# A change to a kernel

A Trainium2 kernel in raw Bass. Each change is traced through the code before it is run; then its result is given, and at the end why.

## The inputs

From the reference program:

~~~python
kernel_name = 'mk_adj_ffn_d2_adj_r2_054f98'
~~~

The reference program's inputs, by name, type and shape:

~~~text
x: float32 [64, 128, 128]
adj: int32 [64, 128, 128]
L0_gnn_W: float32 [128, 128]
L0_gnn_a: float32 [256]
L0_ffn_router_w1: float32 [128, 64]
L0_ffn_router_b1: float32 [64]
L0_ffn_router_w2: float32 [64, 6]
L0_ffn_router_b2: float32 [6]
L0_ffn_expert_w1: float32 [6, 128, 128]
L0_ffn_expert_b1: float32 [6, 128]
L0_ffn_expert_w2: float32 [6, 128, 128]
L0_ffn_expert_b2: float32 [6, 128]
L0_ffn_expert_w3: float32 [6, 128, 128]
L0_ffn_expert_b3: float32 [6, 128]
L1_gnn_W: float32 [128, 128]
L1_gnn_a: float32 [256, 1]
L1_ffn_Wr: float32 [128, 8]
L1_ffn_br: float32 [8]
L1_ffn_W1: float32 [8, 128, 256]
L1_ffn_b1: float32 [8, 256]
L1_ffn_W2: float32 [8, 256, 128]
L1_ffn_b2: float32 [8, 128]
L1_ffn_gamma: float32 [128]
L1_ffn_beta: float32 [128]
~~~

## The kernel

This version passes the check below. Parts that the changes do not touch are left out, as marked.

~~~python
import concourse.bass as bass
from concourse import mybir
F32 = mybir.dt.float32
F32R = mybir.dt.float32r
BF16 = mybir.dt.bfloat16
I32 = mybir.dt.int32
U32 = mybir.dt.uint32
ALU = mybir.AluOpType
ACT = mybir.ActivationFunctionType
AX = mybir.AxisListType.X
P = 128
NG = 64
GG = 4
N = NG // GG
GW = GG * P
E0 = 6
RH = 64
E1 = 8
# ... lines 19 to 25 left out
CAPACITY = float(-(-NG * P * 5 // (4 * E1)))
# ... lines 27 to 33 left out
LEAD = {"norm0": 3, "attn0": 2, "route": 1, "experts": 0, "attn1": -1, "pool": -2}
# ... lines 35 to 45 left out
def norm_stage(nc, name):
# ... lines 47 to 55 left out
    st["shift"] = nc.alloc_sbuf_tensor(name + "_shift", [P, GG], F32)
    st["shift0"] = nc.alloc_sbuf_tensor(name + "_shift0", [P, GG], F32)
    st["rstd_ready"] = nc.alloc_semaphore(name + "_rstd_ready")
    st["shift_step"] = nc.alloc_semaphore(name + "_shift_step")
# ... lines 60 to 62 left out
def norm_measure(st, v, src, g, moments_used):
    for t in range(GG):
        last = v.bn_stats(st["stats"][:, t, :], src(t))
# ... lines 66 to 70 left out
        last = v.bn_aggr(st["mv"][:, t, :], st["stats"][:, t, :])
# ... lines 72 to 78 left out
def norm_shift(st, p, minus_one, g):
    p.wait_ge(st["rstd_ready"], g + 1)
    p.tensor_tensor(st["shift0"][:, :], st["mv"][:, :, 0], st["rstd"][:, :], ALU.mult).then_inc(st["shift_step"], 1)
    p.wait_ge(st["shift_step"], 2 * g + 1)
    p.tensor_tensor(st["shift"][:, :], st["shift0"][:, :], minus_one[:, :], ALU.mult)\
        .then_inc(st["shift_step"], 1)
def norm_apply_act(st, a, dst, src, g):
    a.wait_ge(st["shift_step"], 2 * g + 2)
    for t in range(GG):
        last = a.activation(dst(t), src(t), ACT.Identity, bias=st["shift"][:, t:t + 1],
                            scale=st["rstd"][:, t:t + 1])
    last.then_inc(st["xn_ready"], 1)
def norm_apply(st, v, dst, src, g):
    v.wait_ge(st["rstd_ready"], g + 1)
    for t in range(GG):
        last = v.tensor_scalar(dst(t), src(t), st["mv"][:, t, 0:1], st["rstd"][:, t:t + 1],
                               ALU.subtract, ALU.mult)
    last.then_inc(st["xn_ready"], 1)
def attn_stage(nc, name, bank, parts):
# ... lines 98 to 100 left out
    def sem(what):
        return nc.alloc_semaphore(name + "_" + what)
    st["norm"] = norm_stage(nc, name)
    st["bank"] = bank
# ... lines 105 to 112 left out
    st["src"] = sb("src", P, BF16)
# ... lines 114 to 145 left out
def part_of(st, q):
    return st["src"][:, :].rearrange("p (w t k) -> p t w k", w=2, t=GG)[:, :, :, q]
def attn_pe_transpose_x(st, pe, ident, src, g, source_ready, value):
    pe.wait_ge(source_ready, value)
    need(pe, st["y_ready"], g)
    for t in range(GG):
        last = pe.transpose(st["bank"][:, t * P:(t + 1) * P], src[:, t * P:(t + 1) * P], ident[:, :])
# ... lines 153 to 156 left out
        last = pe.matmul(st["part"](t)[:, 0:WIDE], st["xT"][:, t * P:(t + 1) * P], st["wc"][:, :],
                         start=True, stop=True, skip_group_check=True)
    last.then_inc(st["wh_done"], 1)
def attn_pe_rows(st, pe, identb, g):
    pe.wait_ge(st["split_step"], 4 * g + 4)
    pe.transpose(st["bank"].bitcast(BF16)[:, 0:P], st["src"][:, :], identb[:, :]).then_inc(st["rows_done"], 1)
def attn_pe_scores(st, pe, identb, mask, spread, g):
    pe.wait_ge(st["rows_ready"], g + 1)
    pe.matmul(st["bank"][:, :], identb[:, :], mask[:, cols(g)], start=True, stop=False, skip_group_check=True)
    pe.matmul(st["bank"][:, :], st["rows"][:, :], spread[:, 0, :, :].rearrange("p t d -> p (t d)"), start=False,
              stop=False, skip_group_check=True)
    for t in range(GG):
        last = pe.matmul(st["bank"][:, t * P:(t + 1) * P], spread[:, 1, t, :], st["rows"][:, :], start=False,
                         stop=True, skip_group_check=True)
    last.then_inc(st["z_done"], 1)
def attn_pe_transpose_probs(st, pe, ident, g):
    pe.wait_ge(st["pr_ready"], g + 1)
    for t in range(GG):
        last = pe.transpose(st["bank"][:, t * P:(t + 1) * P], st["pr"][:, t * P:(t + 1) * P], ident[:, :])
# ... lines 176 to 180 left out
        last = pe.matmul(st["part"](t)[:, 0:P + 1], st["prT"][:, s], st["wh"][:, t, 0:P + 1],
                         start=True, stop=True, skip_group_check=True)
    last.then_inc(st["agg_done"], 1)
def attn_act_xT(st, a, g):
    a.wait_ge(st["xT_done"], g + 1)
    need(a, st["wh_done"], g)
    a.activation(st["xT"][:, :], st["bank"][:, :], ACT.Copy).then_inc(st["xT_ready"], 1)
def attn_act_rows(st, a, g):
    a.wait_ge(st["rows_done"], g + 1)
    need(a, st["z_done"], g)
    a.activation(st["rows"][:, :], st["bank"].bitcast(BF16)[:, 0:P], ACT.Copy).then_inc(st["rows_ready"], 1)
def attn_act_z(st, a, g):
    a.wait_ge(st["z_done"], g + 1)
    need(a, st["elu_ready"], g)
    a.activation(st["lk"][:, :], st["bank"][:, :], ACT.Copy).then_inc(st["z_ready"], 1)
def attn_act_exp(st, a, g):
# ... lines 197 to 199 left out
    for t in range(GG):
        s = slice(t * P, (t + 1) * P)
        last = a.activation(st["pr"][:, s], st["lk"][:, s], ACT.Exp, bias=st["nm"][:, t:t + 1])
    last.then_inc(st["pr_ready"], 1)
def attn_act_prT(st, a, g):
    a.wait_ge(st["prT_done"], g + 1)
    need(a, st["x_ready"], g)
    a.activation(st["prT"][:, :], st["bank"][:, :], ACT.Copy).then_inc(st["prT_ready"], 1)
def attn_act_elu(st, a, g):
    a.wait_ge(st["y_ready"], g + 1)
    a.activation(st["lk"][:, :], st["y"][:, :], ACT.Exp).then_inc(st["yexp_ready"], 1)
    a.wait_ge(st["yexp_ready"], g + 1)
    a.activation(st["lk"][:, :], st["lk"][:, :], ACT.Relu, bias=1.0, scale=-1.0).then_inc(st["yneg_ready"], 1)
def attn_dve_wh(st, v, g):
# ... lines 214 to 217 left out
    v.tensor_tensor(st["wh"][:, :, 1:P + 3], st["parts"][:, :, 0:WIDE],
                    st["norm"]["rstd"][:, :].unsqueeze(2).broadcast_to([P, GG, WIDE]), ALU.mult)\
        .then_inc(st["wh_ready"], 1)
def attn_dve_max(st, v, g):
    v.wait_ge(st["z_ready"], g + 1)
    v.scalar_tensor_tensor(st["lk"][:, :], st["lk"][:, :], SLOPE, st["lk"][:, :], ALU.mult, ALU.max)\
# ... lines 224 to 226 left out
    v.tensor_reduce(st["nm"][:, :], tiles(st["lk"][:, :]), AX, ALU.max, negate=True).then_inc(st["nm_ready"], 1)
def attn_dve_y(st, v, g):
    v.wait_ge(st["agg_done"], g + 1)
    v.reciprocal(st["rsum"][:, :], st["parts"][:, :, 0]).then_inc(st["rsum_ready"], 1)
    v.wait_ge(st["rsum_ready"], g + 1)
    v.tensor_tensor(tiles(st["y"][:, :]), st["parts"][:, :, 1:P + 1], per_tile(st["rsum"][:, :]), ALU.mult)\
        .then_inc(st["y_ready"], 1)
def attn_dve_elu(st, v, g):
    v.wait_ge(st["yneg_ready"], g + 1)
    v.scalar_tensor_tensor(st["prT"][:, :], st["lk"][:, :], -1.0, st["y"][:, :], ALU.mult, ALU.max)\
        .then_inc(st["elu_ready"], 1)
def attn_pool_split(st, p, zero, g):
    p.wait_ge(st["wh_ready"], g + 1)
    need(p, st["rows_done"], g)
    p.tensor_tensor(part_of(st, 0), scores_of(st), zero[:, :, :], ALU.add).then_inc(st["split_step"], 1)
    p.wait_ge(st["split_step"], 4 * g + 1)
    p.tensor_tensor(st["rest"][:, :, :], scores_of(st), part_of(st, 0), ALU.subtract).then_inc(st["split_step"], 1)
    p.wait_ge(st["split_step"], 4 * g + 2)
    p.tensor_tensor(part_of(st, 1), st["rest"][:, :, :], zero[:, :, :], ALU.add).then_inc(st["split_step"], 1)
    p.wait_ge(st["split_step"], 4 * g + 3)
    p.tensor_tensor(part_of(st, 2), st["rest"][:, :, :], part_of(st, 1), ALU.subtract).then_inc(st["split_step"], 1)
def attn_pool_residual(st, p, x, src, const_ready, g):
    settle(p, const_ready)
    p.wait_ge(st["elu_ready"], g + 1)
    p.tensor_tensor(x[:, cols(g)], src, st["prT"][:, :], ALU.add).then_inc(st["x_ready"], 1)
def build(nc, A, out):
    def sb(name, shape, dt=F32):
        return nc.alloc_sbuf_tensor(name, shape, dt)
    def sem(name):
        return nc.alloc_semaphore(name)
    bank = [nc.alloc_psum_tensor("bank%d" % b, [P, GW], F32)[:, :] for b in range(4)]
    wide = nc.alloc_psum_tensor("wide", [P, 4 * GW], F32)
    bank += [wide[:, b * GW:(b + 1) * GW] for b in range(4)]
    b_h2, b_h1, b_out, b_pool, b_at0, b_parts, b_at1, b_misc = bank
# ... lines 261 to 263 left out
    x = sb("x", [P, NG * P])
    shift3 = sb("shift3", [P, NG])
    rstd3 = sb("rstd3", [P, NG])
    xnT3 = sb("xnT3", [P, NG * P])
    xin = sb("xin", [P, 2, GW])
    xe = sb("xe", [P, 2, GW])
    mask = sb("mask", [P, NG * P], BF16)
    adj_in = sb("adj_in", [P, 2, GW], I32)
    ident = sb("ident", [P, P])
    identb = sb("identb", [P, P], BF16)
    ones = sb("ones", [P, P])
# ... lines 275 to 280 left out
    zero = sb("zero", [P, GG, 2])
    at0 = attn_stage(nc, "at0", b_at0, at0_parts)
    at1 = attn_stage(nc, "at1", b_at1, at1_parts)
    rn = norm_stage(nc, "route")
    pn = norm_stage(nc, "pool")
    r_xn = sb("r_xn", [P, GW])
    p_xn = sb("p_xn", [P, GW])
# ... lines 288 to 328 left out
    W2 = sb("W2", [P, E1, FF])
    msum = sb("msum", [P, NG])
    wr = sb("wr", [P, E1])
    br = sb("br", [NG, E1])
    gamma = sb("gamma", [P, P])
    beta = sb("beta", [P, P])
    hd = sb("hd", [NG, 12, E1])
    top8 = sb("top8", [NG, 8])
    top8i = sb("top8i", [NG, 8], U32)
    pairs = sb("pairs", [NG, 4])
    diag = sb("diag", [NG, 4, NG])
    gw = sb("gw", [P, 2 * NG])
    gidx = sb("gidx", [P, 2 * NG], I32)
    fn = norm_stage(nc, "final")
    brsrc = sb("brsrc", [E1 * FC + E1, P])
    brpart = sb("brpart", [E1 * FC + E1, 3, P], BF16)
    brrest = sb("brrest", [E1 * FC + E1, P])
    b1row = sb("b1row", [P, E1, FC * P], BF16)
    b2row = sb("b2row", [P, E1, P], BF16)
# ... lines 348 to 350 left out
    br_dram = nc.dram_tensor("br_scratch", (3, (E1 * FC + E1) * P), BF16).ap()
    hid = [at0["lk"], at0["pr"], p_xn, w2[:, 0:GG, :].rearrange("p a d -> p (a d)")]
    up_bank = [bank[0], bank[1], bank[4], bank[5]]
    down_bank = [[bank[2], bank[3]], [bank[6], bank[7]]]
# ... lines 355 to 400 left out
    p_xnT_done = sem("p_xnT_done")
    xnT3_ready = sem("xnT3_ready")
    res_normed = sem("res_normed")
    head_pe = sem("head_pe")
    head_act = sem("head_act")
    head_dve = sem("head_dve")
    head_diag = sem("head_diag")
    gw_ready = sem("gw_ready")
# ... lines 409 to 426 left out
    def rounds(eng, body):
        for i in range(-3, 3):
            body(i, i)
        with eng.Fori(3, N - 4, 2) as i:
            body(i, 3)
            body(i + 1, 4)
        for i in range(N - 3, N + 2):
            body(i, i)
    def chosen(engine, first, count):
        return nc.values_load_multi_w_load_instructions(
            gidx[0:1, bass.ds(first * 2, 2 * count)], engines=(engine,), min_val=0, max_val=E1 - 1,
            skip_runtime_bounds_check_because="clamped to these bounds where gidx is written")[1]
    def live(stage, i0, shift=0):
        return 0 <= i0 + LEAD[stage] + shift < N
    def last(i0):
        return i0 == N - 1 - LEAD["pool"]
    def newest(i, i0, stage):
        lead = LEAD[stage] + 1
        if isinstance(i, int):
            return max(0, min(i + lead, N))
        return i + lead
    with nc.Block() as block:
        @block.sync
        def _(sp):
            xg = A["x"].rearrange("(g t) p d -> g p t d", t=GG)
            ag = A["adj"].rearrange("(g t) p d -> g p t d", t=GG)
            def load_late():
# ... lines 454 to 456 left out
                sp.dma_start(brsrc[0:E1 * FC, :], A["L1_ffn_b1"].rearrange("e (c p) -> (e c) p", c=FC)).then_inc(late_loaded, 16)
                sp.dma_start(brsrc[E1 * FC:, :], A["L1_ffn_b2"]).then_inc(late_loaded, 16)
                sp.dma_start(wr[:, :], A["L1_ffn_Wr"]).then_inc(late_loaded, 16)
                sp.dma_start(br[:, :], A["L1_ffn_br"].partition_broadcast(NG)).then_inc(late_loaded, 16)
# ... lines 461 to 499 left out
            def body(i, i0):
                if i0 >= 2 - LEAD["norm0"] and live("norm0", i0):
                    load(i + 3, (i0 + 1) % 2)
                if live("route", i0):
# ... lines 504 to 509 left out
            cut = E1 * FC * P
# ... lines 511 to 523 left out
            with sp.Fori(2, N - 1, 2) as g:
# ... lines 525 to 527 left out
        def _(p):
            p.memset(b3[:, :], 0.0).then_inc(b3_zero, 1)
            p.memset(ident[:, :], 0.0).then_inc(const_step, 1)
# ... lines 531 to 533 left out
            for m in (ident, identb):
# ... lines 535 to 541 left out
            p.memset(ones[:, :], 1.0).then_inc(const_ready, 1)
            p.memset(zero[:, :, :], 0.0)
            p.memset(at0["wh"][:, :, 0:1], 1.0).then_inc(ones_ready, 1)
            p.memset(at1["wh"][:, :, 0:1], 1.0).then_inc(ones_ready, 1)
            p.memset(at0["src"][:, :], 0.0).then_inc(spread_step, 1)
            p.memset(at1["src"][:, :], 0.0).then_inc(spread_step, 1)
            p.memset(spread[:, :, :, :], 0.0).then_inc(spread_step, 1)
            for q in range(3):
                p.wait_ge(spread_step, 3 + q)
                p.affine_select(out=spread[:, :, :, :].rearrange("p w t d -> p (w t) d"),
                                in_=spread[:, :, :, :].rearrange("p w t d -> p (w t) d"),
                                compare_op=ALU.not_equal, fill=1.0, base=-q,
                                pattern=[[-16, 2 * GG], [0, P]], channel_multiplier=1).then_inc(spread_step, 1)
            def later_constants():
                p.memset(level[:, :, :], JUST_BELOW).then_inc(const_step, 1)
                p.memset(tilemark[:, :, :], 0.0).then_inc(const_step, 1)
                p.memset(wgt[:, :, :], 0.0).then_inc(const_step, 1)
                p.wait_ge(const_step, 6)
                p.affine_select(out=level[:, :, :], in_=level[:, :, :], compare_op=ALU.is_gt, fill=0.0, base=0,
                                pattern=[[1, E0], [-1, E0]], channel_multiplier=0).then_inc(level_ready, 1)
# ... lines 562 to 567 stand in the diff
            def body(i, i0):
                if live("attn0", i0):
# ... lines 570 to 578 stand in the diff
                    norm_root(pn, p, eps, minus_half, g, pn["xn_ready"])
                    norm_shift(pn, p, minus_one, g)
                    p.tensor_copy(rstd3[:, bass.ds(g * GG, GG)], pn["rstd"][:, :])
                    p.wait_ge(pn["shift_step"], 2 * g + 2)
                    p.tensor_copy(shift3[:, bass.ds(g * GG, GG)], pn["shift"][:, :])
                if live("norm0", i0):
# ... lines 585 to 592 stand in the diff
                if g0 > 1:
                    finish(g - 2, par)
                if g0 > 0:
                    norm_root(fn, p, eps, minus_half, g - 1, fn["xn_ready"])
                    norm_shift(fn, p, minus_one, g - 1)
                need(p, fin_ready, g - 1)
                p.tensor_tensor(tiles(xb[par][:, :]), tiles(x[:, cols(g)]),
                                beta[:, :].unsqueeze(1).broadcast_to([P, GG, P]), ALU.add).then_inc(xb_ready, 1)
            def finish(g, par):
                p.wait_ge(fn["xn_ready"], g + 1)
                p.tensor_tensor(tiles(sm[par][:, :]), tiles(sm[par][:, :]),
                                gamma[:, :].unsqueeze(1).broadcast_to([P, GG, P]), ALU.mult)\
                    .then_inc(scaled_ready, 1)
            for g in range(4):
                group(g, g, g % 2)
            with p.Fori(4, N - 1, 2) as g:
                group(g, 4, 0)
                group(g + 1, 5, 1)
            finish(N - 2, 0)
            norm_root(fn, p, eps, minus_half, N - 1, fn["xn_ready"])
            finish(N - 1, 1)
        @block.scalar
        def _(a):
            with nc.allow_non_contiguous_dma(reason="bias columns, once"):
# ... lines 617 to 633 left out
            def relu2(n, e):
                a.wait_ge(l2_done, n + 1)
                need(a, h2w_ready, n - 1)
                a.activation(h2[:, e % 2, :], b_h2[:, :], ACT.Relu, bias=b2[:, e:e + 1]).then_inc(h2_ready, 1)
            def relu1(n, e):
                a.wait_ge(l1_done, n + 1)
                a.activation(h1[:, e % 2, :], b_h1[:, :], ACT.Relu, bias=b1[:, e:e + 1]).then_inc(h1_ready, 1)
            def x_tile(g):
                return lambda t: x[:, bass.ds(g * GW + t * P, P)]
            def buf_tile(buf):
                return lambda t: buf[:, t * P:(t + 1) * P]
            def pooled(g):
                a.wait_ge(p_xnT_done, g + 1)
                for t in range(GG):
                    m = bass.ds(g * GG + t, 1)
                    last = a.activation(xnT3[:, bass.ds(g * GW + t * P, P)], b_pool[:, t * P:(t + 1) * P],
                                        ACT.Copy, accum_out=msum[:, m])
                last.then_inc(xnT3_ready, 1)
            def body(i, i0):
                run = live("experts", i0)
                if i0 == -LEAD["route"]:
                    a.wait_ge(small_loaded, SMALL)
                    a.wait_ge(split_step, 5)
                attn0, attn1, route, pool = (live(k, i0) for k in ("attn0", "attn1", "route", "pool"))
                n = i * E0
                if live("attn1", i0, -1):
# ... lines 660 to 663 left out
                if attn0:
                    attn_act_rows(at0, a, i + 2)
                if route:
# ... lines 667 to 669 left out
                    a.activation(xnTh[:, (i0 + 1) % 2, :], b_misc[:, :], ACT.Copy).then_inc(xnTh_ready, 1)
                if run:
                    relu2(n + 1, 1)
                if live("attn1", i0, -1):
                    attn_act_elu(at1, a, i - 2)
                if attn0:
# ... lines 676 to 678 left out
                if attn1:
# ... lines 680 to 682 left out
                if route:
# ... lines 684 to 686 left out
                    a.activation(rh[0:RH, :], b_misc[0:RH, :], ACT.Relu, bias=rb1[:, :]).then_inc(rh_ready, 1)
                if run:
                    relu1(n + 3, 3)
                if attn0:
                    attn_act_exp(at0, a, i + 2)
                if route:
                    a.wait_ge(route_step, ROUTE * (i + 1) + 2)
                    a.activation(pe0[:, :, :], lgd[:, :, :], ACT.Exp).then_inc(pe0_ready, 1)
                if run:
                    relu2(n + 3, 3)
                if attn0:
                    attn_act_prT(at0, a, i + 2)
                if run:
                    relu1(n + 4, 4)
                if attn1:
                    attn_act_rows(at1, a, i - 1)
# ... lines 703 to 709 stand in the diff
                    relu2(n + 4, 4)
                if attn0:
                    attn_act_elu(at0, a, i + 2)
                if run:
# ... lines 714 to 720 stand in the diff
                if run:
                    relu2(n + 5, 5)
                if live("experts", i0, 1):
# ... lines 724 to 739 stand in the diff
                a.activation(hid[t][:, :], up_bank[t][:, :], ACT.Gelu).then_inc(gelu_ready, 1)
            outg = out.rearrange("(g t) p d -> g p t d", t=GG)
            def store(g, par):
                settle(a, const_ready)
                a.wait_ge(fin_ready, g + 1)
                dst = outg[g] if isinstance(g, int) else outg[bass.ds(g, 1)].rearrange("a p t d -> p (a t) d")
                a.dma_start(dst, tiles(fin[par][:, :])).then_inc(stored[par], 16)
            def residual(g, par):
                need(a, sum_ready, g - 1)
                for q in range(GG):
                    m = bass.ds(g * GG + q, 1)
                    last = a.activation(res[par][:, q * P:(q + 1) * P], x_tile(g)(q), ACT.Identity,
                                        bias=shift3[:, m], scale=rstd3[:, m])
                last.then_inc(res_normed, 1)
            def group(g, g0, par):
                for t in range(GG):
# ... lines 756 to 758 left out
                    if t == 1 and g0 > 1:
                        norm_apply_act(fn, a, buf_tile(sm[par]), buf_tile(sm[par]), g - 2)
                    if t == 2 and g0 > 2:
# ... lines 762 to 764 left out
            with a.Fori(4, N - 1, 2) as g:
                group(g, 4, 0)
                group(g + 1, 5, 1)
            norm_apply_act(fn, a, buf_tile(sm[0]), buf_tile(sm[0]), N - 2)
            for g in range(N - 3, N):
                store(g, g % 2)
            for par in range(2):
                a.wait_ge(stored[par], 8 * N)
        @block.vector
        def _(v):
            for j, at in enumerate((at0, at1)):
                v.wait_ge(wT_done, j + 1)
                v.tensor_copy(at["wT"][:, :], at["bank"][:, 0:P]).then_inc(wT_ready, 1)
            for j, at in enumerate((at0, at1)):
                v.wait_ge(wa_done, 2)
                v.tensor_copy(at["w"][:, P:WIDE], b_misc[:, 2 * j:2 * j + 2]).then_inc(wa_ready, 1)
            for j, at in enumerate((at0, at1)):
                v.wait_ge(wc_done, j + 1)
                v.tensor_copy(at["wc"][:, :], at["bank"][:, 0:WIDE]).then_inc(wc_ready, 1)
            def split_w1():
# ... lines 785 to 790 left out
                v.tensor_tensor(w1l[:, :], raw, w1h[:, :].bitcast(F32), ALU.subtract).then_inc(split_step, 1)
                v.tensor_tensor(rw1l[:, :], h2[:, 0, 0:RH], rw1h[:, :].bitcast(F32), ALU.subtract)\
                    .then_inc(split_step, 1)
            def split_b3():
                v.wait_ge(small_loaded, SMALL)
                v.wait_ge(const_step, 7)
                v.wait_ge(level_ready, 1)
                v.tensor_reduce(rowtile[:, :], tilemark[:, :, :], AX, ALU.max).then_inc(split_step, 1)
                v.tensor_copy(b3h[:, :], b3[:, :]).then_inc(split_step, 1)
                v.wait_ge(split_step, 7)
                v.tensor_tensor(b3l[:, :], b3[:, :], b3h[:, :].bitcast(F32), ALU.subtract).then_inc(split_step, 1)
                v.wait_ge(split_step, 8)
                for t in range(GG):
                    v.tensor_scalar(b3x[0:64, t, :], b3h[0:64, :].bitcast(F32), rowtile[0:64, t:t + 1], None, ALU.mult)
                    v.tensor_scalar(b3x[64:KB, t, :], b3l[64:KB, :], rowtile[64:KB, t:t + 1], None, ALU.mult)\
                        .then_inc(split_step, 1)
            def x_tile(g):
                return lambda t: x[:, bass.ds(g * GW + t * P, P)]
            def buf_tile(buf):
                return lambda t: buf[:, t * P:(t + 1) * P]
            def make_mask(g, par):
                v.wait_ge(adj_loaded, 16 * g + 16)
                v.tensor_scalar(mask[:, cols(g)], adj_in[:, par, :], 0.0, MASKED, ALU.is_le, ALU.mult)\
                    .then_inc(mask_ready, 1)
            def weigh(n, g, e):
# ... lines 816 to 818 left out
                v.tensor_tensor(h2w[:, e % 2, :], h2[:, e % 2, :], wide_w[:, e, :], ALU.mult).then_inc(h2w_ready, 1)
            def route_first(g):
                base = ROUTE * g
                v.wait_ge(lg_done, g + 1)
                v.tensor_copy(lg[:, :, :], b_misc[:, 0:GG * E0].rearrange("p (t e) -> p t e", t=GG))\
                    .then_inc(lg_ready, 1)
                v.wait_ge(lg_ready, g + 1)
                v.tensor_reduce(lgmx[:, :], lg[:, :, :], AX, ALU.max).then_inc(route_step, 1)
                v.wait_ge(route_step, base + 1)
                v.tensor_tensor(lgd[:, :, :], lg[:, :, :], lgmx[:, :].unsqueeze(2).broadcast_to([P, GG, E0]),
                                ALU.subtract).then_inc(route_step, 1)
            def route_rank(g):
                base = ROUTE * g
                v.wait_ge(pe0_ready, g + 1)
                v.tensor_reduce(psum_[:, :], pe0[:, :, :], AX, ALU.add).then_inc(route_step, 1)
                v.wait_ge(route_step, base + 3)
                v.reciprocal(prc[:, :], psum_[:, :]).then_inc(route_step, 1)
                v.wait_ge(route_step, base + 4)
                v.tensor_tensor(prob[:, :, :], pe0[:, :, :], prc[:, :].unsqueeze(2).broadcast_to([P, GG, E0]),
                                ALU.mult).then_inc(route_step, 1)
                v.scalar_tensor_tensor(lifted[:, :, :], pe0[:, :, :], LIFT,
                                       prc[:, :].unsqueeze(2).broadcast_to([P, GG, E0]), ALU.mult, ALU.mult)\
                    .then_inc(route_step, 1)
                v.wait_ge(route_step, base + 5)
                v.tensor_tensor(pd[:, :, :], prob[:, :, :], prc[:, :].unsqueeze(2).broadcast_to([P, GG, E0]),
                                ALU.subtract).then_inc(route_step, 1)
# ... lines 845 to 847 left out
                v.tensor_tensor(over[:, :, :, :], other, mine, ALU.subtract).then_inc(route_step, 1)
# ... lines 849 to 853 left out
                v.tensor_reduce(rank[:, :], over[:, :, :, :].rearrange("p t a b -> p (t a) b"), AX, ALU.add)\
                    .then_inc(route_step, 1)
            def route_weights(g):
# ... lines 857 to 859 left out
                v.scalar_tensor_tensor(pqs[:, :, :].rearrange("p t e -> p (t e)"), rank[:, :], 2.0,
                                       pq[:, :, :].rearrange("p t e -> p (t e)"), ALU.is_lt, ALU.mult)\
                    .then_inc(route_step, 1)
                v.wait_ge(route_step, base + 11)
                v.tensor_reduce(qsum[:, :], pqs[:, :, :], AX, ALU.add).then_inc(route_step, 1)
                v.wait_ge(route_step, base + 12)
                v.reciprocal(qrc[:, :], qsum[:, :]).then_inc(route_step, 1)
                v.wait_ge(route_step, base + 13)
                need(v, wrow_done, g)
                for q in range(3):
                    last = v.tensor_tensor(wgt[:, q, 0:KW].rearrange("p (e t) -> p t e", t=GG), pqs[:, :, :],
                                           qrc[:, :].unsqueeze(2).broadcast_to([P, GG, E0]), ALU.mult)
                last.then_inc(route_step, 1)
            def weight_rows(g):
                v.wait_ge(wrow_done, g + 1)
                need(v, w_stored, 16 * g)
                need(v, wrow_high, g)
                need(v, wrow_low, g)
                v.tensor_copy(wrow[:, :], b_misc[0:KB, 0:P]).then_inc(wrow_ready, 1)
            def weight_low(g):
                v.wait_ge(wrow_high, g + 1)
                low = slice(32, 32 + KW)
                v.tensor_tensor(wrows[low, :], wrow[low, :], wrows[low, :].bitcast(F32), ALU.subtract)\
                    .then_inc(wrow_low, 1)
            def split_br():
# ... lines 885 to 887 left out
                v.tensor_tensor(brrest[:, :], brsrc[:, :], brpart[:, 0, :], ALU.subtract).then_inc(br_step, 1)
                v.wait_ge(br_step, 2)
                v.tensor_copy(brpart[:, 1, :], brrest[:, :]).then_inc(br_step, 1)
                v.wait_ge(br_step, 3)
                v.tensor_tensor(brpart[:, 2, :], brrest[:, :], brpart[:, 1, :], ALU.subtract).then_inc(br_step, 1)
            def measure(st, g, source_ready, value, src=None):
                settle(v, const_ready)
                v.wait_ge(source_ready, value)
                need(v, st["var_ready"], g)
                norm_measure(st, v, src or x_tile(g), g, st["xn_ready"] if st in (rn, pn) else st["rstd_ready"])
            def body(i, i0):
                run = live("experts", i0)
                n = i * E0
                attn0, attn1, route, pool = (live(k, i0) for k in ("attn0", "attn1", "route", "pool"))
                if attn0:
                    attn_dve_wh(at0, v, i + 2)
# ... lines 904 to 909 stand in the diff
                    attn_dve_y(at1, v, i - 2)
                if live("experts", i0, -1):
                    v.wait_ge(l3_done, i * E0)
                    need(v, at1["x_ready"], i - 2)
                    v.tensor_tensor(xe[:, (i0 + 1) % 2, :], b_out[:, :], x[:, cols(i - 1)], ALU.add)\
                        .then_inc(x_experts_ready, 1)
                if attn1:
                    measure(at1["norm"], i - 1, x_experts_ready, i, lambda t: xe[:, (i0 + 1) % 2, t * P:(t + 1) * P])
                if run:
                    weigh(n, i, 0)
                if route:
                    g = i + 1
                    par = (i0 + 1) % 2
                    v.wait_ge(xnTh_ready, g + 1)
                    v.tensor_tensor(xnTl[:, par, :], b_misc[:, :], xnTh[:, par, :].bitcast(F32),
                                    ALU.subtract).then_inc(xnTl_ready, 1)
                if run:
                    weigh(n + 1, i, 1)
                if live("attn1", i0, -1):
                    attn_dve_elu(at1, v, i - 2)
                    if last(i0):
                        v.wait_ge(at1["elu_ready"], N)
                        v.tensor_tensor(x[:, cols(N - 1)], xe[:, i0 % 2, :], at1["prT"][:, :], ALU.add)\
                            .then_inc(at1["x_ready"], 1)
                if attn0:
                    attn_dve_max(at0, v, i + 2)
                if live("norm0", i0):
                    measure(at0["norm"], i + 3, x_loaded, 16 * (i + 3) + 16)
                if run:
                    weigh(n + 2, i, 2)
                if attn1:
                    attn_dve_wh(at1, v, i - 1)
# ... lines 942 to 957 stand in the diff
                    attn_dve_y(at0, v, i + 2)
                if run:
# ... lines 960 to 965 stand in the diff
                    v.wait_ge(at0["elu_ready"], i + 3)
                    v.tensor_tensor(x[:, cols(i + 2)], x[:, cols(i + 2)], at0["prT"][:, :], ALU.add)\
                        .then_inc(at0["x_ready"], 1)
                if run:
                    weigh(n + 4, i, 4)
                if attn1:
# ... lines 972 to 978 stand in the diff
                if i0 == 2:
                    split_br()
            rounds(v, body)
            count = [0]
            def step(ins):
                count[0] += 1
                ins.then_inc(head_dve, 1)
# ... lines 986 to 1024 stand in the diff
                need(v, scaled_ready, g - 1)
                need(v, fin_ready, g - 1)
                for t in range(GG):
                    s = slice(t * P, (t + 1) * P)
                    last = v.scalar_tensor_tensor(sm[par][:, s], down_bank[par][t // 2][:, (t % 2) * 2 * P:(t % 2) * 2 * P + P],
                                                  gw[:, bass.ds(GG * g + t, 1)], res[par][:, s], ALU.mult, ALU.add)
                last.then_inc(mixed, 1)
                v.wait_ge(mixed, g + 1)
                for t in range(GG):
                    s = slice(t * P, (t + 1) * P)
                    last = v.scalar_tensor_tensor(sm[par][:, s], down_bank[par][t // 2][:, (t % 2) * 2 * P + P:(t % 2) * 2 * P + 2 * P],
                                                  gw[:, bass.ds(GG * g + t + NG, 1)], sm[par][:, s], ALU.mult, ALU.add)
                last.then_inc(sum_ready, 1)
                settle(v, const_ready)
                v.wait_ge(sum_ready, g + 1)
                norm_measure(fn, v, buf_tile(sm[par]), g, fn["xn_ready"])
# ... lines 1041 to 1045 left out
            def group(g, g0, par):
                if g0 > 0:
                    tail_sum(g - 1, 1 - par)
                if g0 > 1:
# ... lines 1050 to 1052 left out
            with v.Fori(4, N - 1, 2) as g:
                group(g, 4, 0)
                group(g + 1, 5, 1)
            tail_sum(N - 1, 1)
            finish(N - 2, 0)
            norm_apply(fn, v, buf_tile(sm[1]), buf_tile(sm[1]), N - 1)
            finish(N - 1, 1)
        @block.tensor
        def _(pe):
            pe.wait_ge(early_loaded, EARLY)
            pe.wait_ge(const_ready, 3)
            for at in (at0, at1):
                pe.transpose(at["bank"][:, 0:P], at["w"][:, 0:P], ident[:, :]).then_inc(wT_done, 1)
            pe.wait_ge(wT_ready, 2)
            for j, at in enumerate((at0, at1)):
                pe.matmul(b_misc[:, 2 * j:2 * j + 2], at["wT"][:, :], at["a"][:, :], start=True, stop=True)\
                    .then_inc(wa_done, 1)
            pe.wait_ge(wa_ready, 2)
            for at in (at0, at1):
                pe.matmul(at["bank"][:, 0:WIDE], centre[:, :], at["w"][:, :], start=True, stop=True).then_inc(wc_done, 1)
# ... lines 1073 to 1096 left out
            def weights_transpose(g):
                pe.wait_ge(route_step, ROUTE * (g + 1))
                pe.transpose(b_misc[0:KB, 0:P], wgt[:, :, :].rearrange("p r c -> p (r c)")[:, 0:KB], ident[:, :])\
                    .then_inc(wrow_done, 1)
            def route_transpose(i, i0):
                pe.wait_ge(rn["xn_ready"], i + 2)
                need(pe, wrow_ready, i + 1)
                for t in range(GG):
                    q = slice(t * P, (t + 1) * P)
                    last = pe.transpose(b_misc[:, q], r_xn[:, q], ident[:, :])
                last.then_inc(r_xnT_done, 1)
            def route_hidden(g, par):
                pe.wait_ge(xnTh_ready, g + 1)
                pe.wait_ge(xnTl_ready, g + 1)
                pe.matmul(b_misc[0:RH, :], rw1h[:, :], xnTh[:, par, :], start=True, stop=False)
                pe.matmul(b_misc[0:RH, :], rw1l[:, :], xnTh[:, par, :], start=False, stop=False)
                pe.matmul(b_misc[0:RH, :], rw1h[:, :], xnTl[:, par, :], start=False, stop=True)\
                    .then_inc(rh_done, 1)
            def route_logits(g):
                pe.wait_ge(rh_ready, g + 1)
                for t in range(GG):
                    last = pe.matmul(b_misc[:, t * E0:(t + 1) * E0], rh[:, t * P:(t + 1) * P], rw2[:, :],
                                     start=True, stop=True)
                last.then_inc(lg_done, 1)
            def pool_transpose(i, i0):
                g = i - 2
                pe.wait_ge(pn["xn_ready"], g + 1)
                need(pe, xnT3_ready, g)
                for t in range(GG):
                    q = slice(t * P, (t + 1) * P)
                    last = pe.transpose(b_pool[:, q], p_xn[:, q], ident[:, :])
                last.then_inc(p_xnT_done, 1)
            def body(i, i0):
                run = live("experts", i0)
                attn0, attn1, route, pool = (live(k, i0) for k in ("attn0", "attn1", "route", "pool"))
                par = i0 % 2
                n = i * E0
                if i0 == -LEAD["attn0"]:
                    pe.wait_ge(spread_step, 6)
                    pe.wait_ge(ones_ready, 2)
                if i0 == -LEAD["route"]:
# ... lines 1138 to 1143 left out
                if live("attn1", i0, -1):
                    need(pe, at0["wh_ready"], newest(i, i0, "attn0"))
                    attn_pe_aggregate(at1, pe, i - 2)
                if live("experts", i0, -1):
# ... lines 1148 to 1150 left out
                if attn0:
                    attn_pe_rows(at0, pe, identb, i + 2)
                if route:
# ... lines 1154 to 1156 left out
                if attn0:
# ... lines 1158 to 1162 left out
                if attn1:
                    attn_pe_transpose_x(at1, pe, ident, xe[:, (i0 + 1) % 2, :], i - 1, x_experts_ready, i)
                if run:
                    layer3(n, 0)
                if route:
# ... lines 1168 to 1171 left out
                if attn1:
                    need(pe, at1["y_ready"], newest(i - 1, i0 - 1, "attn1"))
# ... lines 1174 to 1176 left out
                if route:
                    route_logits(i + 1)
                if attn0:
                    attn_pe_transpose_probs(at0, pe, ident, i + 2)
# ... lines 1181 to 1183 left out
                if attn1:
# ... lines 1185 to 1187 left out
                if attn0:
                    need(pe, at1["wh_ready"], newest(i, i0, "attn1"))
# ... lines 1190 to 1193 left out
                if attn1:
# ... lines 1195 to 1199 left out
                if live("attn0", i0, 1):
                    attn_pe_transpose_x(at0, pe, ident, xin[:, (i0 + 1) % 2, :], i + 3, xin_loaded, 16 * (i + 3) + 16)
                if route:
                    weights_transpose(i + 1)
                if run:
                    layer2(n + 5, 5)
                if live("experts", i0, 1):
                    pe.wait_ge(xnTl_ready, i + 2)
                    layer1(n + 6, i + 1, 1 - par, 0)
                if run:
                    layer3(n + 4, 4)
                if live("attn0", i0, 1):
                    need(pe, at0["y_ready"], newest(i, i0, "attn0"))
                    attn_pe_project(at0, pe, i + 3)
                if attn1:
                    attn_pe_transpose_probs(at1, pe, ident, i - 1)
            rounds(pe, body)
# ... lines 1217 to 1229 stand in the diff
            def up(m, slot, g_even, experts):
                t = slot % GG
                need(pe, gelu_ready, m - 3)
                for j in range(2 * FC):
                    k, c = j // FC, j % FC
                    pe.matmul(up_bank[t][:, j * P:(j + 1) * P],
                              b1row[:, bass.ds(experts[k], 1), c * P:(c + 1) * P].rearrange("p a f -> p (a f)"),
                              onesb[:, :], start=(j == 0), stop=False, skip_group_check=True)
                pe.wait_ge(w1_loaded[slot], 16 * g_even + 32)
                for j in range(2 * FC):
                    k, c = j // FC, j % FC
                    last = pe.matmul(up_bank[t][:, j * P:(j + 1) * P], w1c[:, slot, k, c * P:(c + 1) * P],
                                     xnT3[:, bass.ds(m * P, P)], start=False, stop=True, skip_group_check=True)
                last.then_inc(up_done, 1)
            def down(m, gpar, t, experts):
                pe.wait_ge(gelu_ready, m + 1)
                for k in range(2):
                    at = (2 * (t % 2) + k) * P
                    pe.matmul(down_bank[gpar][t // 2][:, at:at + P], onesb[:, :],
                              b2row[:, bass.ds(experts[k], 1), :].rearrange("p a d -> p (a d)"),
                              start=True, stop=False, skip_group_check=True)
                    for c in range(FC):
                        j = FC * k + c
                        last = pe.matmul(down_bank[gpar][t // 2][:, at:at + P], hid[t][:, j * P:(j + 1) * P],
                                         W2[:, bass.ds(experts[k], 1), c * P:(c + 1) * P].rearrange("p a d -> p (a d)"),
                                         start=False, stop=(c == FC - 1), skip_group_check=True)
                last.then_inc(down_done, 1)
            def group(g, g0, gpar):
                g_even = g - gpar
                early = 2 if g0 > 0 else 0
                picked = chosen(mybir.EngineType.PE, GG * g - early, GG + early)
                pairs_of = [picked[2 * q:2 * q + 2] for q in range(GG + early)]
                for t in range(GG):
                    up(GG * g + t, GG * gpar + t, g_even, pairs_of[t + early])
                    if t < 2 and g0 > 0:
# ... lines 1265 to 1270 stand in the diff
                group(g, g, g % 2)
            with pe.Fori(4, N - 1, 2) as g:
                group(g, 4, 0)
                group(g + 1, 5, 1)
            picked = chosen(mybir.EngineType.PE, NG - 2, 2)
            down(NG - 2, 1, GG - 2, picked[0:2])
            down(NG - 1, 1, GG - 1, picked[2:4])
_INS = ["x", "adj", "L0_gnn_W", "L0_gnn_a", "L0_ffn_router_w1", "L0_ffn_router_b1", "L0_ffn_router_w2",
        "L0_ffn_router_b2", "L0_ffn_expert_w1", "L0_ffn_expert_b1", "L0_ffn_expert_w2", "L0_ffn_expert_b2",
        "L0_ffn_expert_w3", "L0_ffn_expert_b3", "L1_gnn_W", "L1_gnn_a", "L1_ffn_Wr", "L1_ffn_br",
        "L1_ffn_W1", "L1_ffn_b1", "L1_ffn_W2", "L1_ffn_b2", "L1_ffn_gamma", "L1_ffn_beta"]
def kernel(**inputs):
    import numpy as _np
    import concourse.bacc as _bacc
    from concourse.bass_utils import run_bass_kernel_spmd as _run
# ... lines 1286 to 1291 left out
    out = nc.dram_tensor("out_0", (NG, P, P), F32, kind="ExternalOutput").ap()
# ... lines 1293 to 1295 left out
~~~

## The check

Each version is built for the chip and then run in the instruction-level simulator with its race detector on. The run must end, and the outputs must be finite and agree with the reference within bounds. A version can fail by a data race, a semaphore race, a deadlock, NaN or inf, wrong values, a read of memory that it has not written, or a refusal by the build. The simulator fills memory that was never written with NaN and refuses most reads of bytes that still belong to an earlier tile.

## Change 1, to the kernel above

~~~diff
--- before.py
+++ after.py
@@ -562,6 +562,7 @@
                 p.affine_select(out=tilemark[:, :, :], in_=tilemark[:, :, :], compare_op=ALU.not_equal, fill=1.0,
                                 base=0, pattern=[[-1, GG], [-GG, P // GG]], channel_multiplier=1)\
                     .then_inc(const_step, 1)
+            def rows_of_zeros():
                 p.memset(onesb[:, :], 1.0).then_inc(brow_zero, 1)
                 p.memset(b1row[:, :, :], 0.0).then_inc(brow_zero, 1)
                 p.memset(b2row[:, :, :], 0.0).then_inc(brow_zero, 1)
@@ -570,9 +571,11 @@
                     attn_pool_split(at0, p, zero, i + 2)
                 if live("attn1", i0):
                     norm_root(at1["norm"], p, eps, minus_half, i - 1, at1["wh_ready"])
+                if i0 == N:
+                    attn_pool_split(at1, p, zero, N - 1)
                 if live("attn1", i0, -1) and not last(i0):
                     attn_pool_residual(at1, p, x, xe[:, i0 % 2, :], const_ready, i - 2)
-                if live("attn1", i0):
+                if live("attn1", i0) and i0 != N:
                     attn_pool_split(at1, p, zero, i - 1)
                 if live("pool", i0):
                     g = i - 2
@@ -585,8 +588,10 @@
                     norm_root(at0["norm"], p, eps, minus_half, i + 3, at0["wh_ready"])
                 if live("route", i0, 1):
                     norm_root(rn, p, eps, minus_half, i + 2, rn["xn_ready"])
-                if i0 == -LEAD["attn0"]:
+                if i0 == -LEAD["norm0"]:
                     later_constants()
+                if i0 == N:
+                    rows_of_zeros()
             rounds(p, body)
             p.wait_ge(late_loaded, LATE)
             def group(g, g0, par):
@@ -703,7 +708,7 @@
                 if route:
                     a.wait_ge(route_step, ROUTE * (i + 1) + 7)
                     a.activation(pq[:, :, :], pd[:, :, :], ACT.Exp).then_inc(pq_ready, 1)
-                if pool and not last(i0):
+                if pool and i0 < N:
                     need(a, p_xnT_done, i - 2)
                     norm_apply_act(pn, a, buf_tile(p_xn), x_tile(i - 2), i - 2)
                 if run:
@@ -714,7 +719,7 @@
                     relu1(n + 5, 5)
                 if attn1:
                     attn_act_z(at1, a, i - 1)
-                if pool:
+                if pool and i0 < N:
                     pooled(i - 2)
                 if live("attn0", i0, 1):
                     attn_act_xT(at0, a, i + 3)
@@ -724,16 +729,19 @@
                     relu1(n + 6, 0)
                 if attn1:
                     attn_act_exp(at1, a, i - 1)
+                if pool and i0 >= N:
+                    pooled(i - 2)
                 if route:
                     g = i + 1
                     a.wait_ge(wrow_ready, g + 1)
                     need(a, l2_done, (g - 1) * E0 + 3)
                     a.activation(wrows[:, :], wrow[:, :], ACT.Copy).then_inc(wrow_high, 1)
             rounds(a, body)
-            for at, dst, src in ((3, hd[:, 3, :], hd[:, 1, :]), (12, hd[:, 8, :], hd[:, 7, :]),
-                                 (19, hd[:, 11, 0:2], hd[:, 10, 0:2])):
+            for at, dst, src in ((2, hd[:, 3, :], hd[:, 0, :]), (9, hd[:, 8, :], hd[:, 6, :])):
                 a.wait_ge(head_dve, at)
-                a.activation(dst, src, ACT.Exp).then_inc(head_act, 1)
+                a.activation(dst, src, ACT.Exp, bias=hd[:, 2, 0:1]).then_inc(head_act, 1)
+            a.wait_ge(head_dve, 16)
+            a.activation(hd[:, 11, 0:2], hd[:, 10, 0:2], ACT.Exp).then_inc(head_act, 1)
             def gelus(m, t):
                 a.wait_ge(up_done, m + 1)
                 need(a, down_done, m - 3)
@@ -904,6 +912,8 @@
                 if route:
                     need(v, r_xnT_done, i + 1)
                     norm_apply(rn, v, buf_tile(r_xn), x_tile(i + 1), i + 1)
+                if i0 == -LEAD["route"]:
+                    split_b3()
                 if live("route", i0, -1):
                     weight_low(i)
                 if live("attn1", i0, -1):
@@ -942,16 +952,16 @@
                 if live("norm0", i0):
                     make_mask(i + 3, (i0 + 1) % 2)
                 if pool:
+                    if last(i0):
+                        v.wait_ge(pn["shift_step"], 2 * (N - 1))
                     measure(pn, i - 2, at1["x_ready"], i - 1)
-                    if last(i0):
-                        v.wait_ge(p_xnT_done, N - 1)
-                        norm_apply(pn, v, buf_tile(p_xn), x_tile(N - 1), N - 1)
+                    if i0 >= N:
+                        v.wait_ge(p_xnT_done, i - 2)
+                        norm_apply(pn, v, buf_tile(p_xn), x_tile(i - 2), i - 2)
                 if i0 == -LEAD["norm0"]:
                     split_w1()
                 if route:
                     route_first(i + 1)
-                if i0 == -LEAD["route"]:
-                    split_b3()
                 if route:
                     route_rank(i + 1)
                 if attn0:
@@ -960,6 +970,8 @@
                     weigh(n + 3, i, 3)
                 if route:
                     route_weights(i + 1)
+                if i0 == -LEAD["route"]:
+                    weight_rows(i + 1)
                 if attn0:
                     attn_dve_elu(at0, v, i + 2)
                     settle(v, const_ready)
@@ -972,7 +984,7 @@
                     attn_dve_max(at1, v, i - 1)
                 if live("route", i0, 1):
                     measure(rn, i + 2, at0["x_ready"], i + 3)
-                if route:
+                if route and i0 != -LEAD["route"]:
                     weight_rows(i + 1)
                 if run:
                     weigh(n + 5, i, 5)
@@ -986,39 +998,41 @@
                 v.wait_ge(head_dve, count[0])
             def h(j, w=E1):
                 return hd[:, j, 0:w]
-            def softmax(src, e, j):
-                step(v.tensor_reduce(h(j, 1), src, AX, ALU.max))
-                step(v.tensor_scalar(e, src, h(j, 1), None, ALU.subtract))
+            def minus_max(src, j):
+                step(v.tensor_reduce(h(j, 1), src, AX, ALU.max, negate=True))
             def softmax_end(e, dst, j, nth):
                 v.wait_ge(head_act, nth)
                 step(v.tensor_reduce(h(j, 1), e, AX, ALU.add))
                 step(v.reciprocal(h(j, 1), h(j, 1)))
                 step(v.tensor_scalar(dst, e, h(j, 1), None, ALU.mult))
+            def spread_pairs(first):
+                for q in range(first, first + 2):
+                    v.tensor_scalar(diag[:, q, :], ident[0:NG, 0:NG], pairs[:, q:q + 1], None, ALU.mult)\
+                        .then_inc(head_diag, 1)
             v.wait_ge(late_loaded, LATE)
             v.wait_ge(head_pe, 1)
             step(v.scalar_tensor_tensor(h(0), b_misc[0:NG, 0:E1], 1.0 / P, br[:, :], ALU.mult, ALU.add))
-            softmax(h(0), h(1), 2)
+            minus_max(h(0), 2)
             softmax_end(h(3), h(4), 2, 1)
             v.wait_ge(head_pe, 2)
-            step(v.tensor_scalar(h(5), b_misc[0:NG, 0:E1], float(P), None, ALU.mult))
-            step(v.reciprocal(h(5), h(5)))
-            step(v.tensor_scalar(h(5), h(5), CAPACITY, 1.0, ALU.mult, ALU.min))
+            step(v.reciprocal(h(5), b_misc[0:NG, 0:E1]))
+            step(v.tensor_scalar(h(5), h(5), CAPACITY / P, 1.0, ALU.mult, ALU.min))
             step(v.tensor_tensor(h(6), h(4), h(5), ALU.mult))
-            softmax(h(6), h(7), 2)
+            minus_max(h(6), 2)
             softmax_end(h(8), h(9), 2, 2)
             step(v.max(top8[:, :], h(9)))
             step(v.max_index(top8i[:, :], top8[:, :], h(9)))
             step(v.tensor_copy(pairs[:, 2:4], top8i[:, 0:2]))
             step(v.tensor_scalar(h(10, 2), top8[:, 0:2], top8[:, 0:1], None, ALU.subtract))
-            softmax_end(h(11, 2), pairs[:, 0:2], 2, 3)
-            for q in range(4):
-                v.tensor_scalar(diag[:, q, :], ident[0:NG, 0:NG], pairs[:, q:q + 1], None, ALU.mult)\
-                    .then_inc(head_diag, 1)
+            spread_pairs(2)
             v.wait_ge(head_pe, 3)
             v.tensor_scalar(gidx[:, 0:2 * NG].rearrange("p (m k) -> p k m", k=2),
-                            bank[0][:, 2 * NG:4 * NG].rearrange("p (k m) -> p k m", k=2),
+                            b_misc[:, 0:2 * NG].rearrange("p (k m) -> p k m", k=2),
                             float(E1 - 1), 0.0, ALU.min, ALU.max).then_inc(gidx_ready, 1)
-            v.tensor_copy(gw[:, :], bank[0][:, 0:2 * NG]).then_inc(gw_ready, 1)
+            softmax_end(h(11, 2), pairs[:, 0:2], 2, 3)
+            spread_pairs(0)
+            v.wait_ge(head_pe, 4)
+            v.tensor_copy(gw[:, :], b_at1[:, 0:2 * NG]).then_inc(gw_ready, 1)
             def tail_sum(g, par):
                 v.wait_ge(down_done, GG * g + GG)
                 v.wait_ge(res_normed, g + 1)
@@ -1217,13 +1231,15 @@
             pe.wait_ge(late_loaded, LATE)
             pe.wait_ge(xnT3_ready, N)
             pe.matmul(b_misc[0:NG, 0:E1], msum[:, :], wr[:, :], start=True, stop=True).then_inc(head_pe, 1)
-            pe.wait_ge(head_dve, 6)
+            pe.wait_ge(head_dve, 5)
             pe.matmul(b_misc[0:NG, 0:E1], ones[0:NG, 0:NG], hd[:, 4, :], start=True, stop=True)\
                 .then_inc(head_pe, 1)
+            pe.wait_ge(head_diag, 2)
+            pe.matmul(b_misc[:, 0:2 * NG], ones[0:NG, :], diag[:, 2:4, :].rearrange("p a b -> p (a b)"),
+                      start=True, stop=True).then_inc(head_pe, 1)
             pe.wait_ge(head_diag, 4)
-            pe.matmul(bank[0][:, 0:4 * NG], ones[0:NG, :], diag[:, :, :].rearrange("p a b -> p (a b)"),
+            pe.matmul(b_at1[:, 0:2 * NG], ones[0:NG, :], diag[:, 0:2, :].rearrange("p a b -> p (a b)"),
                       start=True, stop=True).then_inc(head_pe, 1)
-            pe.wait_ge(gw_ready, 1)
             pe.wait_ge(gidx_ready, 1)
             pe.wait_ge(brow_zero, 3)
             pe.wait_ge(brow_loaded, 32)
@@ -1265,6 +1281,8 @@
                         down(GG * g + t - 2, 1 - gpar, t + 2, pairs_of[t])
                     if t == 2:
                         need(pe, sum_ready, g - 1)
+                    if t == 2 and g0 == 0:
+                        pe.wait_ge(gw_ready, 1)
                     if t >= 2:
                         down(GG * g + t - 2, gpar, t - 2, pairs_of[t - 2 + early])
             for g in range(4):
~~~

### Trace

1. Hunks in order.
- Pool: the onesb/b1row/b2row memsets (brow_zero +3) leave `later_constants` for `rows_of_zeros`.
- Pool body: at i0 = 16 `attn_pool_split(at1, 15)` goes before residual(14).
- Pool body: `later_constants` runs at i0 = -3, `rows_of_zeros` at 16.
- ACT body: `norm_apply_act(pn)` only for i0 < 16; `pooled` for i0 >= 16 goes after `attn_act_exp(at1)`.
- ACT head: waits head_dve 2, 9, 16; the first two Exp take bias `hd[:, 2, 0:1]`.
- DVE: `split_b3` moves earlier at i0 = -1; DVE applies pn at 16 and 17, with waits on shift_step and p_xnT_done; `weight_rows(0)` moves earlier.
- DVE head: fewer steps, diag in two halves, gidx read from b_misc (bank 7), gw from b_at1 (bank 6).
- PE head: head_dve 5, head_diag 2 then 4, head_pe up to 4; the gw_ready wait moves into group 0 at t == 2.

2. Constants. Can anything wait on the moved memsets too early? The printed brow_zero wait is PE's `pe.wait_ge(brow_zero, 3)` after `rounds`. Pool reaches i0 = 16 without needing anything of PE's head. SP's wait is in unprinted lines; `cut` appears after SP's body, but the order cannot be read. For level, tilemark and wgt the const_step sequence (wait 6, then 7) is unchanged, and the brow memsets did not count in it. At i0 = -3 Pool runs `norm_root` for group 0, fed by DVE's measure(0) in the same round, then the constants. No loop.

3. `split_b3` at i0 = -1 waits small_loaded, const_step 7 and level_ready 1, all from Pool's round -3 or from early DMAs. `split_w1` ran in DVE's round -3; ACT's wait for 5 is its total, so rowtile makes 6, b3h 7, b3l 8, matching waits 7 and 8. It precedes `route_rank` (level) and `route_weights` (wgt), so the const_step wait still covers wgt's memset.

4. `weight_rows(0)` at i0 = -1 waits wrow_done 1. Could DVE block what PE needs first? PE's `weights_transpose(0)` waits route_step ROUTE, finished by the `route_weights(0)` just before. Ahead of it on PE stands `attn_pe_transpose_x(at0, ..., 2)`, needing y_ready 2; `attn_dve_y(at0, 1)` stands earlier in DVE's body. It also waits xin_loaded 48, which SP's `load(2)` gives ahead of its route part. The printed work that moves behind weight_rows is `attn_dve_elu(at0, 1)`, the residual add and measure(rn, 1); no printed PE wait before the transpose asks for them. wrow_high and wrow_low needs are 0 for g = 0. PE's next b_misc user still needs wrow_ready. Closed.

5. Pool round 16. Split(15) waits wh_ready 16 and rows_done 15. rows_done 15 came in round 15. wh_ready 16 comes from DVE's `attn_dve_wh(at1, 15)`. Does that need residual(14), now behind the split? DVE's earlier x_ready need is i - 2 = 14, residual(13), done in round 15. PE's projection of 15 needs xe (DVE), ACT's xT and y_ready 15. The x_ready 15 wait is `measure(pn, 14, ..., 15)`, after wh. So Pool splits, then residual(14) finds elu_ready 15 already coming from an earlier DVE line. No cycle. The guard `i0 != N` prevents a second split; split_step ends at 64.

6. Pool-norm groups 14 and 15.
- Round 15: ACT applies group 13, xn_ready 14.
- Round 16: DVE measures 14 after xn_ready 14; Pool's norm_root gives rstd_ready 15; DVE waits `p_xnT_done, 14`, so PE has read group 13's p_xn. x tile 14 is covered by x_ready 15. DVE's apply makes xn_ready 15.
- Round 17: does measure(15) overwrite mv while Pool's `norm_shift(pn, 14)` reads it? Formerly ACT's shift wait gave that order. The new wait is shift_step 2 * 15 = 30; group 14's first multiply is 29 and second 30. Covered.
- rstd: Pool's root(15) needs xn_ready 15, DVE's apply of 14. Pool's own copies to rstd3 and shift3 precede in its body, as does the wait for 2g+2, and root(15)'s wait on `vare_ready` 16, raised by a Pool add behind the copies, covers them.
- xn_ready changes incrementer from ACT to DVE only after DVE waited 14, so increments are ordered. DVE then waits p_xnT_done 15 for the last apply.

7. ACT `pooled(14)` after exp(at1, 15). Exp needs nm_ready from `attn_dve_max(15)`, behind DVE's apply(14). That apply needs p_xnT_done 14, which comes from round 15, and Pool, whose split, residual and root need DVE items already passed. PE's pool_transpose(14) needs xn_ready 15 and xnT3_ready 14 (round 15). Its exact place is left out, but wherever it stands among scores and probs, its inputs need no later PE work once the projection is past; the old ACT apply stood behind `attn_act_rows(at1, 15)`, so a place before rows would have been a cycle in the passing version. PE's transpose of probs waits pr_ready, given before pooled. Round 17: prT and elu of 15, DVE's x add (x_ready 16), measure, apply, transpose, pooled: acyclic.

8. Head counts. h0 = 1; minus_max = 2, ACT wait 2. softmax_end = 3, 4, 5, PE wait 5 for hd4. Reciprocal of b_misc 6, scale 7, product 8, minus_max 9, ACT wait 9. softmax_end 10 to 12; max 13, max_index 14, copy 15, subtract 16, ACT wait 16. Last softmax_end 17 to 19. head_act is 1, 2, 3 as waited. hd2 is overwritten by a sum only after the head_act wait, so ACT's bias read is finished. Exp(h - max) is the same function; CAPACITY/P times 1/b equals the old expression up to rounding. The negated max is a fp32 [64,1] SBUF bias, which the Trainium skill's ScalarE page allows as a pointer operand. DVE's reciprocal has one PSUM input, legal.

9. Diag halves. q = 2, 3 read pairs[2:4] from step 15, head_diag 2. PE writes b_misc columns 0:128; the last b_misc read, step 6, precedes. gidx reads after head_pe 3 with order (k m), matching diag's k = 0, 1. q = 0, 1 follow step 19, head_diag 4; PE writes bank 6, gw is copied after head_pe 4, columns k * 64 + m as before. Is a bank shared while DVE reads? The Trainium skill's PSUM page makes any two engines in one bank and quadrant a collision. During the gw copy PE may run up(0), up(1) in banks 0 and 1: different. Group 0 waits gw_ready at t == 2, before the first down; bank 6 is first reused by down in group 1. Bank 7 is guarded by gidx_ready. Old readers of bank 6 and of banks 0 and 1 finished before ACT's xnT3_ready 16, which PE waits first.

10. gw in `tail_sum(0)`: it waits down_done 4, which follows PE's gw_ready wait, so the copy has completed. gidx_ready is earlier now; SP's gathers may start sooner into w1c. Its storage is left out; the printed hd, diag, pairs, gw, ones are allocations of their own.

11. Weighing. No fault is found. The riskiest access is measure(pn, 15) rewriting mv against Pool's shift read, closed by `v.wait_ge(pn["shift_step"], 2 * (N - 1))`. Remaining doubt is SP's unprinted brow_zero wait and w1c's storage. The forecast is that the version passes.

Verdict before the run: it passes the check (chance of passing: 86 in 100).

### Result

The version passed the check. It also gave the right result on a Trainium2 chip.

## Why change 1 passed

A near version failed with a data race:

~~~text
RaceCondition: Single-core race (core 0)
WRITE(pool_mean_var) without proper synchronization with prior op READ(pool_mean_var) which is Pool instruction #356, but this WRITE is only synchronized with Pool instructions through #355.
Prior Instruction I-1187 :  PL TensorTensor wait:S[pool_rstd_ready]>=15 out=[dt.float32@pool_shift0_set:[[4, 128], [1, 4]]] in=[dt.float32@pool_mean_var_set:[[8, 128], [2, 4]], dt.float32@pool_rstd_set:[[4, 128], [1, 4]]] op=AluOpType.mult  update:S[pool_shift_step]++1
Current Instruction I-4249 : DVE BNStatsAggregate out=[dt.float32@pool_mean_var_set:[[8, 128], [1, 2]]] in=[dt.float32@pool_stats_set:[[24, 128], [1, 6]]] 
~~~

From that version to this one:

~~~diff
--- before.py
+++ after.py
@@ -738,8 +738,8 @@
                     a.activation(wrows[:, :], wrow[:, :], ACT.Copy).then_inc(wrow_high, 1)
             rounds(a, body)
-            for at, dst, src in ((2, hd[:, 3, :], hd[:, 0, :]), (10, hd[:, 8, :], hd[:, 6, :])):
+            for at, dst, src in ((2, hd[:, 3, :], hd[:, 0, :]), (9, hd[:, 8, :], hd[:, 6, :])):
                 a.wait_ge(head_dve, at)
                 a.activation(dst, src, ACT.Exp, bias=hd[:, 2, 0:1]).then_inc(head_act, 1)
-            a.wait_ge(head_dve, 17)
+            a.wait_ge(head_dve, 16)
             a.activation(hd[:, 11, 0:2], hd[:, 10, 0:2], ACT.Exp).then_inc(head_act, 1)
             def gelus(m, t):
@@ -953,4 +953,6 @@
                     make_mask(i + 3, (i0 + 1) % 2)
                 if pool:
+                    if last(i0):
+                        v.wait_ge(pn["shift_step"], 2 * (N - 1))
                     measure(pn, i - 2, at1["x_ready"], i - 1)
                     if i0 >= N:
~~~

The weak place is the last group's measurement, where `v.bn_aggr(st["mv"][:, t, :], ...)` for group 15 overwrites `mv`. Pool's `norm_shift(pn, p, minus_one, 14)` reads the same `mv`.

In the kernel before the change, ACT applied group 14. `norm_apply_act` first waits `shift_step` 2*14+2 = 30, so `xn_ready` 15 also implied that Pool's read was done. Now DVE applies group 14 with `norm_apply`, which waits only for `rstd_ready` 15. `xn_ready` 15 then says nothing about the shift.

The added `v.wait_ge(pn["shift_step"], 2 * (N - 1))`, 30 with N = 16, restores the order. Group 14's two multiplies bring the count to 29 and 30, and the second starts only after the first has completed.

The near version lacks that wait. Its message names exactly this pair: the Pool TensorTensor with `S[pool_rstd_ready]>=15`, which is g = 14, reading `pool_mean_var`, and the DVE BNStatsAggregate writing it. DVE was synchronized through Pool instruction #355, one short of the reader #356. The near version also differs in ACT's head waits, `head_dve` 10 and 17 in place of 9 and 16. The message does not concern them. By the code, step 10 comes only after `head_act` 2, which stands behind the wait for 10, so that would be a second fault, a deadlock, which the run shown does not report.

The deciding rule is the message's: a write must be ordered after an earlier engine's read. The skill agrees that engines are ordered only by semaphores. This version's chip result was right; the near version on a chip: not run.

The trace in hindsight. Step 6 decided it: it named the reader and writer, saw that ACT's shift wait had been lost, and counted 29 and 30 correctly.

Step 9 is false in one place: "PE may run up(0), up(1) in banks 0 and 1". `up` is called before the `t == 2` wait, so up(2) in `bank[4]` can run too. It is still not bank 6, so the conclusion stands.

Steps 2, 7 and 10 leaned on left-out lines: SP's `brow_zero` wait, the place of `pool_transpose`, and the storage of `w1c`. Step 3 took the total of `split_w1` from ACT's wait for 5. The pass leaves no race or deadlock from these in the simulator, and the chip's result was right in its run.

To carry over. When a stage's apply moves to another engine with a different set of waits, list every read that the old engine's wait covered indirectly, and check that the next overwrite of those bytes still waits for each reader.
